# A change to a kernel

A Trainium2 kernel in raw Bass. Each change is traced through the code before it is run; then its result is given, and at the end why.

## The inputs

From the reference program:

~~~python
kernel_name = 'mk_audio_tower_d1_tok_audfeat256_r4_9af0e5'
~~~

The reference program's inputs, by name, type and shape:

~~~text
x: float32 [128, 125, 64]
L0_tok_w: float32 [5, 1, 64]
L0_tok_b: float32 [64]
L0_tok_gamma: float32 [64]
L0_tok_beta: float32 [64]
L0_tok_alpha: float32 [64]
L0_attn_A_log: float32 [16]
L0_attn_D_param: float32 [64]
L0_attn_scale: float32 [64]
L0_attn_W_dt: float32 [64, 64]
L0_attn_b_dt: float32 [64]
L0_attn_W_B: float32 [16, 64]
L0_attn_b_B: float32 [16]
L0_attn_W_C: float32 [16, 64]
L0_attn_b_C: float32 [16]
L0_ffn_Wr: float32 [64, 64]
L0_ffn_br: float32 [64]
L0_ffn_W1: float32 [64, 64, 128]
L0_ffn_b1: float32 [64, 128]
L0_ffn_W2: float32 [64, 128, 64]
L0_ffn_b2: float32 [64, 64]
~~~

## The kernel

This version passes the check below. Parts that the changes do not touch are left out, as marked.

~~~python
from contextlib import ExitStack
import concourse.bass as bass
from concourse import mybir
F32 = mybir.dt.float32
I32 = mybir.dt.int32
U32 = mybir.dt.uint32
U8 = mybir.dt.uint8
BF16 = mybir.dt.bfloat16
ALU = mybir.AluOpType
ACT = mybir.ActivationFunctionType
ET = mybir.EngineType
AX_X = mybir.AxisListType.X
P = 128
T_IN = 125
C = 64
TAPS = 5
L = 63
GL = 7
NG = L // GL
CHUNKS = 3
GPC = NG // CHUNKS
CL = GL * GPC
NGQ = 2
NGP = NG - NGQ
SL = 16
NSL = -(-L // SL)
PL = 8
NPL = -(-L // PL)
PUT = 3
PN = 2
N = 16
S = L + 1
DC = 16
NDC = C // DC
U = DC * S
BANK = 512
E = 64
HID = 128
TOK = P * L
ROW = 68
SHARES = ((0, 16), (16, 40), (40, L))
UNIT = 4
UNITS = [-(-(z - a + E // 2) // UNIT) for a, z in SHARES]
PAIRS = [UNIT * n for n in UNITS]
UROWS = 2 * UNIT * P
QG = 8
NQ = -(-L // QG)
QP = 2
OUTS = [(a, min(a + 8, 56)) for a in range(0, 56, 8)] + [(56, 60), (60, L)]
PARTS = ((0, 8), (8, 16), (16, 24), (24, 40), (40, L))
QN = 3
EPS_GN = 0.001
EPS_LN = 1e-05
DT_MIN = 1e-19
DT_RESTART = 1e18
NPROJ = C + 2 * N
H_CR, HCP_CR, ADD_CR, G_CR, H2_CR = 4, 4, 2, 1, 1
RING = 4
XRING = 8
WRING = XRING + 15
YRING = 4
LAG_H, LATE = 2, 4
STEPS = [-(-n // 2) for n in PAIRS]
PAIR0, UNIT0, STEP0 = ([sum(v[:h]) for h in range(len(SHARES) + 1)] for v in (PAIRS, UNITS, STEPS))
WROW = HID + C + 1
BLOCK = 4 * P * WROW
OUT = 2 * C
CQ = -(-L // 8)
IDS = 32
FIRST_STEP = 44
LAG = 16
EVERY = 2
GROUP_AT = {6: 3, 12: 4, 20: 5, 40: 6, 44: 7, 48: 8}
OFFSETS_AT = {26: 2, 52: 3}
STEP_AT = {d: (d - FIRST_STEP - LAG) * STEP0[-1] // 153 for d in range(FIRST_STEP + LAG + EVERY, FIRST_STEP + LAG + 154, EVERY)}
BIAS_AT = {212 + 3 * q: q + 1 for q in range(CQ)}
def slab(n):
    return slice(SL * n, min(SL * (n + 1), L))
def share_at(bounds, i):
    return [i < z for z in bounds[1:]].index(True)
def pairs_of(i):
    h = share_at(STEP0, i)
    d = i - STEP0[h]
    return range(PAIR0[h] + 2 * d, PAIR0[h] + min(2 * d + 2, PAIRS[h]))
def in_share(n):
    return n - PAIR0[share_at(PAIR0, n)]
def step_of(n):
    return STEP0[share_at(PAIR0, n)] + in_share(n) // 2
def eight(g):
    return slice(PL * g, min(PL * (g + 1), L))
def span_of(g):
    return slice(QG * g, min(QG * (g + 1), L))
def part_of(g):
    return [QG * g < z for a, z in PARTS].index(True)
def groups_of(h):
    a, z = SHARES[h]
    return range(a // QG, -(-z // QG))
def dve_rounds(steps):
    return steps + LATE - LAG_H
def unit_of(n):
    return UNIT0[share_at(PAIR0, n)] + in_share(n) // UNIT
class Chain:
    def __init__(self, eng, sem, at=0):
        self.eng, self.sem, self.at = eng, sem, at
    def link(self, ins):
        ins.then_inc(self.sem, 1)
        self.at = self.at + 1
        self.eng.wait_ge(self.sem, self.at)
def build(nc, x, w, b, gamma, beta, alpha, A_log, D_param, scale, W_dt, b_dt, W_B, b_B, W_C, b_C,
          Wr, br, W1, b1, W2, b2, out):
    sorted_rows, expert_out = ([nc.dram_tensor(f"{name}{k}", (UNITS[k] * UROWS, C), F32, kind="Internal").ap()
                                for k in range(len(SHARES))] for name in ("sorted_rows", "expert_out"))
    packed = nc.dram_tensor("packed", (E, P, WROW), F32, kind="Internal").ap()
    with ExitStack() as ctx:
        def sb(name, shape, dt=F32):
            return ctx.enter_context(nc.sbuf_tensor(name, shape, dt))
        def sem(name):
            return ctx.enter_context(nc.semaphore(name))
        XPAIRS = L + 2
        x_w1 = sb("x_w1", [P, XPAIRS * P])
        hg = sb("hg", [P, L, C])
        xp1 = sb("xp1", [P, L, ROW])
# ... lines 123 to 144 left out
        gn = sb("gn", [P, 6])
        pad_rows = sb("pad_rows", [P, 2 * UNIT * C])
        mx = sb("mx", [P, L, 8])
        mi = sb("mi", [P, L, 8], U32)
# ... lines 149 to 171 left out
        hh_flat = hh_ring[:, :, :].rearrange("p k n -> p (k n)")
        wtap = hh_ring[:, 4, BANK:BANK + TAPS * C].rearrange("p (k d) -> p k d", d=C)
        ctmp = hh_ring[:, 4, 0:GL * C].rearrange("p (l d) -> p l d", d=C)
        gtmp = hh_flat[:, 0:2 * SL * C].rearrange("p (k l d) -> p k l d", k=2, d=C)
        h_gamma = xt[:, 0:L * C].rearrange("p (l d) -> p l d", d=C)
        xn_flat = xp1[:, :, :].rearrange("p l r -> p (l r)")
        xn = xn_flat[:, 0:(L + 1) * C].rearrange("p (l d) -> p l d", d=C)
        uP = x_w1[:, 0:PUT * PL // 2 * P].rearrange("p (k n) -> p k n", k=PUT)
        w_flat = w_ring[:, :, :].rearrange("p k n -> p (k n)")
        tmp = xt[:, 0:C * S]
        tmp3 = tmp.rearrange("p (d s) -> p d s", s=S)
        dt3 = dt.rearrange("p (d s) -> p d s", s=S)
        one_hot = hh_flat[:, 0:L * E].bitcast(BF16).rearrange("p (c l e) -> p c l e", c=2, e=E)
        picked = w_flat[:, 0:2 * QG * E]
        row_i = w_flat[:, 2 * QG * E:2 * QG * E + 8 * L].bitcast(I32).rearrange("p (k c l) -> p k c l", k=4, c=2)
        nT = xt[:, 0:3 * BANK].rearrange("p (k n) -> p k n", k=3)
        comb = [v.rearrange("p (l e) -> p l e", e=E) for v in (us_lg[:, 0:(L + 1) * E], hh_flat[:, 0:(L + 1) * E])]
        cT = w_flat[:, 0:2 * BANK].rearrange("p (k n) -> p k n", k=2)
        o = XRING * 2 * WROW
        w_places = [v[:, 2 * WROW * k:2 * WROW * (k + 1)].rearrange("p (t n) -> p t n", t=2)
                    for v, count in ((x_w1, XRING), (dt_t, 10), (bc[:, :, :].rearrange("p n s -> p (n s)"), 5))
                    for k in range(count)]
        hc_ring = x_w1[:, o:o + 4 * U].rearrange("p (k n) -> p k n", k=4)
        rows_in = x_w1[:, o:o + RING * UNIT * P].rearrange("p (k q n) -> p k q n", k=RING, n=P)
        o += RING * UNIT * P
        xT_e = x_w1[:, o:o + 4 * P].rearrange("p (k q n) -> p k q n", k=2, n=P)
        o += 4 * P
        hT_e = x_w1[:, o:o + 8 * P].rearrange("p (k t q n) -> p k t q n", k=2, t=2, n=P)
        o += 8 * P
        y_e = x_w1[:, o:o + YRING * 4 * C].rearrange("p (k q t d) -> p k q t d", k=YRING, q=2, d=C)
        y1 = xt[:, 0:L * C].rearrange("p (l d) -> p l d", d=C)
        y2 = xt[:, L * C:2 * L * C].rearrange("p (l d) -> p l d", d=C)
        ps = ctx.enter_context(nc.psum_tensor("ps", [P, 8, BANK], F32))
        def banks(a, n):
            return ps[:, a:a + n, :].rearrange("p k n -> p (k n)")
        s_x = [sem(f"s_x{g}") for g in range(NG)]
        s_settled = sem("s_settled")
        s_xready = sem("s_xready")
        s_vecs = sem("s_vecs")
        s_wcol = sem("s_wcol")
        s_wproj = sem("s_wproj")
        s_moew = sem("s_moew")
        s_pack = sem("s_pack")
        s_padw = sem("s_padw")
        s_zero = sem("s_zero")
        s_pool = sem("s_pool")
        s_ident = sem("s_ident")
        s_consts = sem("s_consts")
        s_wconv = sem("s_wconv")
# ... lines 221 to 288 left out
        s_disp = [sem(f"s_disp{k}") for k in range(len(SHARES))]
        s_rows = [sem(f"s_rows{k}") for k in range(RING)]
        s_win = [sem(f"s_win{k}") for k in range(WRING)]
        s_pstep = sem("s_pstep")
        s_astep = sem("s_astep")
        s_dstep = sem("s_dstep")
        s_st = [sem(f"s_st{k}") for k in range(YRING)]
        s_yl = [[sem(f"s_yl{k}_{g}") for g in range(len(OUTS))] for k in range(2)]
        s_comb = sem("s_comb")
        s_cT = sem("s_cT")
        s_cTc = sem("s_cTc")
        s_cb = sem("s_cb")
        s_cbc = sem("s_cbc")
        s_b2 = sem("s_b2")
        s_fin = sem("s_fin")
        s_out = sem("s_out")
        def h_buf(k, n=1):
            return hh_ring[:, k % 4:k % 4 + n, :].rearrange("p k (d s) -> p k d s", s=S)[:, :, :, 1:S]
        def hc_buf(k, n=1):
            return hc_ring[:, k % 4:k % 4 + n, :].rearrange("p k (d s) -> p k d s", s=S)[:, :, :, 1:S]
        def w_buf(k, n=1):
            return w_ring[:, k % 4:k % 4 + n, :].rearrange("p k (d s) -> p k d s", s=S)[:, :, :, 1:S]
        def vec_of(k, n=1):
            return bc[:, k:k + n, 1:S].unsqueeze(2).broadcast_to([P, n, DC, L])
        def w_of(n):
            return w_places[n % WRING]
        def load_rows(eng, n):
            h = share_at(UNIT0, n)
            u = n - UNIT0[h]
            eng.dma_start(rows_in[:, n % RING].rearrange("p q n -> p (q n)"),
                          sorted_rows[h][u * UROWS:(u + 1) * UROWS, :].rearrange("(p t) r -> p (t r)", t=2 * UNIT)
                          ).then_inc(s_rows[n % RING], 16)
        def first_block(i):
            a = GL * (i + NGQ) + (i > 0)
            return a, GL * (i + NGQ + 1) + 1 - a
        def settle(eng):
            eng.sem_inc(s_settled, 1)
        def experts(engine, g):
            return nc.values_load_multi_w_load_instructions(te[0:1, bass.ds(g, IDS)], engines=[engine],
                                                            min_val=0, max_val=(E - 1) * BLOCK,
                                                            skip_runtime_bounds_check_because="te is a count of experts, "
                                                            "clamped to E - 1, times the bytes of a block")[1]
        block = ctx.enter_context(nc.Block())
        @block.sync
        def _(sp):
# ... lines 334 to 336 left out
            for g in range(NG):
                a, z = cut[g] * C, cut[g + 1] * C
                sp.dma_start(x_w1[:, P + a:P + z], flat[:, a:z]).then_inc(s_x[g], 16)
            for v in range(2):
                half = slice(v * C, (v + 1) * C)
                sp.dma_start(wst[0:C, half], W_dt).then_inc(s_wproj, 16)
                sp.dma_start(wst[C:C + N, half], W_B).then_inc(s_wproj, 16)
                sp.dma_start(wst[C + N:NPROJ, half], W_C).then_inc(s_wproj, 16)
            for g in range(NG):
                sp.wait_ge(s_x[g], 16)
                sp.sem_inc(s_xready, 1)
            sp.wait_ge(s_pool, 5)
            for k in range(len(SHARES)):
                sp.dma_start(sorted_rows[k].rearrange("(p j t) r -> p j (t r)", p=P, t=2 * UNIT),
                             pad_rows[:, :].unsqueeze(1).broadcast_to([P, UNITS[k], 2 * UNIT * C])
                             ).then_inc(s_padw, 16)
            sp.wait_ge(s_zero, 6)
# ... lines 354 to 358 left out
            sp.dma_start(packed[:, :, HID:HID + C], W2).then_inc(s_pack, 16)
            sp.dma_start(packed[:, :, HID + C:WROW], b1.unsqueeze(2), allow_slow_non_contiguous=True).then_inc(s_pack, 16)
            sp.wait_ge(s_zero, 7)
            for t in range(2):
                sp.dma_start(b2w[t * C:(t + 1) * C, t * C:(t + 1) * C], b2).then_inc(s_b2, 16)
            blocks = packed.rearrange("e p n -> (e p n)").bitcast(U8)
            def load_weights(h, q, es):
                n = PAIR0[h] + q
                if n >= WRING:
                    sp.wait_ge(s_dstep, dve_rounds(step_of(n - WRING) + 1))
                for t in range(2):
                    sp.dma_start(w_of(n)[:, t, :].bitcast(U8),
                                 blocks[bass.ds(es[t], BLOCK)].rearrange("(p n) -> p n", p=P)
                                 ).then_inc(s_win[n % WRING], 16)
# ... lines 373 to 386 left out
        def _(pool):
# ... lines 388 to 402 left out
            pool.memset(us3[:, :, 0:1], 0.0).then_inc(s_consts, 1)
            blocks = x_w1[:, :].rearrange("p (m h d) -> p m h d", h=2, d=C)
            def conv_here(g):
                a = GL * g
                y = hg[:, a:a + GL, :]
                for k in range(TAPS):
                    m = a + k // 2
                    out = y if k == 0 else ctmp
                    ch.link(pool.tensor_tensor(out, blocks[:, m:m + GL, k % 2, :],
                                               wtap[:, k:k + 1, :].broadcast_to([P, GL, C]), ALU.mult))
                    if k > 0:
                        ch.link(pool.tensor_tensor(y, y, ctmp, ALU.add))
                pool.wait_ge(s_vecs, 16 * 6)
                pool.tensor_tensor(y, y, vecs[:, 0:1, :].broadcast_to([P, GL, C]), ALU.add).then_inc(s_yq, 1)
            def by_gamma(g):
                span = slice(GL * g, GL * (g + 1))
                if g < NGQ:
                    pool.wait_ge(s_yq, g + 1)
                else:
                    pool.wait_ge(s_y, g + 1 - NGQ)
                pool.tensor_tensor(h_gamma[:, span, :], hg[:, span, :], vecs[:, 1:2, :].broadcast_to([P, GL, C]), ALU.mult
                                   ).then_inc(s_hgamma, 1)
# ... lines 425 to 431 left out
            def rest(n):
                m = slab(n)
                pool.wait_ge(s_neg, n + 1)
                pool.tensor_tensor(hg[:, m, :], hg[:, m, :], gtmp[:, n % 2, 0:m.stop - m.start, :], ALU.add
                                   ).then_inc(s_hn, 1)
            def normalise(g):
                m = slice(eight(g).stop - PN, eight(g).stop)
                scale, shift = (lsm[:, i, m].unsqueeze(2).broadcast_to([P, PN, C]) for i in (5, 6))
                pool.wait_ge(s_nm, PL * g // SL + 1)
                ch.link(pool.tensor_tensor(xn[:, m, :], hg[:, m, :], scale, ALU.mult))
                pool.tensor_tensor(xn[:, m, :], xn[:, m, :], shift, ALU.add).then_inc(s_lnq, 1)
            def scaled(n):
                m = slab(n)
                pool.wait_ge(s_ln, min(2 * n + 2, NPL))
                pool.wait_ge(s_lnq, min(2 * n + 2, NPL))
                pool.tensor_tensor(us3[:, :, 1 + m.start:1 + m.stop], xn[:, m, :].rearrange("p l d -> p d l"),
                                   vecs[:, 5, :].unsqueeze(2).broadcast_to([P, C, m.stop - m.start]), ALU.mult
                                   ).then_inc(s_us, 1)
# ... lines 450 to 467 left out
            def inverse_times_u(c):
                span = slice(c * U, (c + 1) * U)
                pool.wait_ge(s_newton, c)
                pool.tensor_tensor(up[:, span], tmp[:, span], us_lg[:, span], ALU.mult).then_inc(s_up, 1)
            def make_w(c, k):
                if k == 0:
                    pool.wait_ge(s_up, c + 1)
                pool.wait_ge(s_h, c * N + k - 2 + H_CR)
                settle(pool)
                pool.tensor_tensor(w_buf(k, 2), up3[:, bass.ds(c * DC, DC), 1:S].unsqueeze(1).broadcast_to([P, 2, DC, L]),
                                   vec_of(k, 2), ALU.mult).then_inc(s_w, 2)
            def times_c(c, k, n):
                pool.wait_ge(s_h, c * N + k + n + H_CR)
                pool.wait_ge(s_add, c * (N + 1) + k - 1 + ADD_CR)
                pool.tensor_tensor(hc_buf(k, n), h_buf(k, n), vec_of(N + k, n), ALU.mult).then_inc(s_hcp, n)
            def chunk(c, last):
                for k in range(0, N, 2):
                    if k + 4 < N:
                        make_w(c, k + 4)
                    elif not last:
                        make_w(c + 1, k + 4 - N)
                    times_c(c, k, 1 if last and k + 2 == N else 2)
# ... lines 490 to 501 left out
            def normalise2(g):
                m = slice(span_of(g).stop - QN, span_of(g).stop)
                scale, shift = (lsm[:, i, m].unsqueeze(2).broadcast_to([P, QN, C]) for i in (5, 6))
                pool.wait_ge(s_nmr, part_of(g) + 1)
                ch.link(pool.tensor_tensor(xn[:, m, :], hg[:, m, :], scale, ALU.mult))
                pool.tensor_tensor(xn[:, m, :], xn[:, m, :], shift, ALU.add).then_inc(s_ln2q, 1)
# ... lines 508 to 510 left out
            def keep_pace(d):
                if d in GROUP_AT:
                    pool.wait_ge(s_hot, GROUP_AT[d])
                if d in OFFSETS_AT:
                    pool.wait_ge(s_off, OFFSETS_AT[d])
                if d in STEP_AT:
                    pool.wait_ge(s_pstep, STEP_AT[d] + LATE)
                if d in BIAS_AT:
                    pool.wait_ge(s_cbc, BIAS_AT[d])
            def send(h, g):
                for c in range(2):
                    for l in range(span_of(g).start, span_of(g).stop):
                        keep_pace(2 * span_of(g).start + c * (span_of(g).stop - span_of(g).start) + l - span_of(g).start)
                        pool.indirect_dma_start(
                            out=sorted_rows[h], out_offset=bass.IndirectOffsetOnAxis(ap=slot_i[:, c, l:l + 1], axis=0),
                            in_=xn[:, l, :], in_offset=None).then_inc(s_disp[h], 16)
# ... lines 527 to 547 left out
        def _(pe):
            def x_transposes(i):
                a, n = first_block(i)
                pe.wait_ge(s_xready, i + NGQ + 1)
                t = banks(2 * (i % 3), 2)
                for j in range(n):
                    last = pe.transpose(t[:, j * P:(j + 1) * P], x_w1[:, (a + j) * P:(a + j + 1) * P], ident[:, :])
                last.then_inc(s_xT, 1)
            def conv(i):
                g = i + NGQ
                o = ps[:, 6 + i % 2, :]
                for j in range(GL + 2):
                    lo, hi = max(j - 2, 0), min(j, GL - 1)
                    m = lo - (j - 2)
                    last = pe.matmul(o[:, lo * C:(hi + 1) * C], xt[:, (GL * g + j) * P:(GL * g + j + 1) * P],
                                     wconv[:, m:m + hi - lo + 1, :],
                                     start=(j == 0), stop=(j == GL + 1), skip_group_check=True)
                last.then_inc(s_conv, 1)
# ... lines 566 to 584 left out
            def project(g):
                pe.wait_ge(s_uTc, g + 1)
                if g >= 2:
                    pe.wait_ge(s_projc, g - 1)
                for j in range(PL // 2):
                    a = NPROJ * 2 * (j % 2)
                    last = pe.matmul(ps[:, 4 + 2 * (g % 2) + j // 2, a:a + 2 * NPROJ], uP[:, g % PUT, j * P:(j + 1) * P],
                                     wcat[:, :], start=True, stop=True)
                last.then_inc(s_proj, 1)
# ... lines 594 to 606 left out
            def ssm_sums(c, last):
                pe.wait_ge(s_h2, c + H2_CR)
                half = DC // 2
                for k in range(-1, N - 1 if last else N):
# ... lines 611 to 619 left out
                    if k < 0:
                        for i in range(2):
                            pe.matmul(ps[:, i, :].rearrange("p (d s) -> p d s", s=S)[:, :, 1:S], ident[:, :],
                                      hg[:, :, bass.ds(c * DC + i * half, half)].rearrange("p l d -> p d l"),
                                      start=False, stop=False, skip_group_check=True)
            with pe.Fori(0, NDC - 1) as c:
                ssm_sums(c, False)
            ssm_sums(NDC - 1, True)
            pe.wait_ge(s_moew, 16 * 3)
            pe.wait_ge(s_h2, NDC - 1 + len(PARTS) + H2_CR)
            def logits_of(g):
                n = span_of(g).stop - QG * g
                if g >= 1:
                    pe.wait_ge(s_lgc, g)
                pe.matmul(ps[:, 2, 0:n * E], ones[0:1, :], br_b[0:1, :].unsqueeze(1).broadcast_to([1, n, E]),
                          start=True, stop=False, skip_group_check=True)
                pe.wait_ge(s_uTc, NPL + g + 1)
                for j in range(-(-n // 2)):
                    a, z = j * P, min((j + 1) * P, n * E)
                    last = pe.matmul(ps[:, 2, a:z], nT[:, g % 3, a:a + P], wr[:, 0:z - a],
                                     start=False, stop=True, skip_group_check=True)
                last.then_inc(s_lg, 1)
            def transposes_of(g):
                pe.wait_ge(s_ln2, g + 1)
                pe.wait_ge(s_ln2q, min(g + 1, QP))
                for j in range(QG // 2):
                    l = QG * g + 2 * j
                    last = pe.transpose(ps[:, 0, j * P:(j + 1) * P], xn[:, l:l + 2, :].rearrange("p l d -> p (l d)"),
                                        ident[:, :])
                last.then_inc(s_uT, 1)
            same, below, every = (squares[:, k, :] for k in range(3))
            counted, totals = ps[:, 3, 0:2 * E], ps[:, 2, 0:E]
            def totals_of(h):
                g = groups_of(h)[-1]
                pe.wait_ge(s_hot, g + 1)
                pe.wait_ge(s_cntc, g)
                pe.matmul(totals, every, counts[:, (g - 1) % 2, E:2 * E], start=True, stop=False, skip_group_check=True)
                for c in range(2):
                    for l in range(span_of(g).start, span_of(g).stop):
                        last = pe.matmul(totals, every, one_hot[:, c, l, :], start=False, stop=(c == 1),
                                         skip_group_check=True)
                last.then_inc(s_tot, 1)
            def counts_of(h, g):
# ... lines 663 to 667 left out
                if not begins:
                    pe.matmul(counted, same, counts[:, (g - 1) % 2, E:2 * E].unsqueeze(1).broadcast_to([P, 2, E]),
                              start=True, stop=False, skip_group_check=True)
                for l in range(v.start, v.stop):
                    last = pe.matmul(counted, same, one_hot[:, 0, l:l + 1, :].broadcast_to([P, 2, E]),
                                     start=(begins and l == v.start), stop=False, skip_group_check=True)
                if not ends:
                    for l in range(v.start, v.stop):
                        last = pe.matmul(counted[:, E:2 * E], same, one_hot[:, 1, l, :], start=False, stop=True,
                                         skip_group_check=True)
                last.then_inc(s_cnt, 1)
            def ranks_of(h, g):
# ... lines 680 to 683 left out
                for c in range(2):
                    r = ps[:, 4 + 2 * (g % 2) + c, 0:n * E]
                    pe.matmul(r, below, one_hot[:, c, v, :], start=True, stop=False, skip_group_check=True)
                    for j in range(n - 1):
                        pe.matmul(r[:, (j + 1) * E:n * E], every,
                                  one_hot[:, c, v.start + j:v.start + j + 1, :].broadcast_to([P, n - 1 - j, E]),
                                  start=False, stop=False, skip_group_check=True)
                    if c == 0 and g == groups_of(h)[0]:
                        continue
# ... lines 693 to 695 left out
                    pe.matmul(r, every, past.unsqueeze(1).broadcast_to([P, n, E]), start=False, stop=False,
                              skip_group_check=True)
            def offsets_of(h, g):
                n = span_of(g).stop - QG * g
                pe.wait_ge(s_off, h + 1)
                for c in range(2):
                    last = pe.matmul(ps[:, 4 + 2 * (g % 2) + c, 0:n * E], per_tile[0:1, :],
                                     first_tile[0:1, :].unsqueeze(1).broadcast_to([1, n, E]),
                                     start=False, stop=True, skip_group_check=True)
                last.then_inc(s_rank, 1)
            def tiles_of(h):
                pe.wait_ge(s_te, h + 1)
                pe.transpose(ps[0:1, 3, 2 * E:2 * E + P], tile_e[:, h:h + 1], ident[:, :]).then_inc(s_teT, 1)
# ... lines 709 to 723 left out
                for g in gs[:-1]:
                    offsets_of(h, g)
                ranks_of(h, gs[-1])
                offsets_of(h, gs[-1])
                if h + 1 < len(SHARES):
                    for g in (gs[-1] + 1, gs[-1] + 2):
                        transposes_of(g)
                        logits_of(g)
                        if g == gs[-1] + 1:
                            tiles_of(h)
                else:
                    tiles_of(h)
            pe.wait_ge(s_tei, len(SHARES))
            def rows_T(i):
                for j, n in enumerate(pairs_of(i)):
                    u = unit_of(n)
                    if in_share(n) % UNIT == 0:
                        pe.wait_ge(s_rows[u % RING], 16 * (u // RING + 1))
                    last = pe.transpose(ps[:, i % 2, j * P:(j + 1) * P], rows_in[:, u % RING, in_share(n) % UNIT, :],
                                        ident[:, :])
                return last
            def hidden(i):
                for n in pairs_of(i):
                    pe.wait_ge(s_win[n % WRING], 32 * (n // WRING + 1))
                for j, n in enumerate(pairs_of(i)):
                    for t in range(2):
                        last = pe.matmul(ps[:, 2 + 2 * (i % 2) + t, j * P:(j + 1) * P],
                                         w_of(n)[t * C:(t + 1) * C, t, 0:HID],
                                         xT_e[t * C:(t + 1) * C, i % 2, j, :], start=True, stop=True)
                return last
            def outputs(i):
                for j, n in enumerate(pairs_of(i)):
                    for t in range(2):
                        last = pe.matmul(ps[:, 6 + i % 2, (2 * j + t) * OUT:(2 * j + t + 1) * OUT], hT_e[:, i % 2, t, j, :],
                                         w_of(n)[:, t, HID + C - OUT:HID + C], start=True, stop=True)
                return last
            for k in range(STEP0[-1] + LATE):
                if k >= LAG_H:
                    pe.wait_ge(s_astep, k - LAG_H + 1)
                if k >= LATE:
                    pe.wait_ge(s_dstep, k - 2 * LAG_H + 1)
                    last = outputs(k - LATE)
                if LAG_H <= k < STEP0[-1] + LAG_H:
                    last = hidden(k - LAG_H)
                if k < STEP0[-1]:
                    last = rows_T(k)
                last.then_inc(s_pstep, 1)
            pe.wait_ge(s_b2, 32)
            pe.wait_ge(s_dstep, dve_rounds(STEP0[-1]))
            def bias_of(q):
                pe.wait_ge(s_cTc, q + 1)
                if q >= 2:
                    pe.wait_ge(s_cbc, q - 1)
                for j in range(4):
                    last = pe.matmul(ps[:, 4 + q % 2, j * P:(j + 1) * P], cT[:, q % 2, j * P:(j + 1) * P], b2w[:, :],
                                     start=True, stop=True)
                last.then_inc(s_cb, 1)
            for q in range(CQ):
# ... lines 782 to 792 left out
        def _(act):
# ... lines 794 to 808 left out
            for i in range(NGP):
                a, n = first_block(i)
                act.wait_ge(s_xT, i + 1)
                act.activation(xt[:, a * P:(a + n) * P], banks(2 * (i % 3), 2)[:, 0:n * P], ACT.Copy).then_inc(s_xTc, 1)
            act.wait_ge(s_wT, 1)
            act.wait_ge(s_zero, 5)
            for v in range(2):
                half = slice(v * C, (v + 1) * C)
                act.activation(wcat[half, v * NPROJ:(v + 1) * NPROJ], ps[half, 0, 0:NPROJ], ACT.Copy).then_inc(s_wcat, 1)
            act.wait_ge(s_gnvar, 1)
            act.activation(gn[:, 2:3], gn[:, 1:2], ACT.Sqrt, bias=eps[:, 0:1]).then_inc(s_gnsd, 1)
            def deviation(n):
                act.wait_ge(s_var, n + 1)
                act.activation(lsm[:, 4, slab(n)], lsm[:, 3, slab(n)], ACT.Sqrt, scale=1.0 / C, bias=eps[:, 1:2]
                               ).then_inc(s_sd, 1)
            def normalise(g):
                act.wait_ge(s_nm, PL * g // SL + 1)
                for l in range(PL * g, eight(g).stop - PN):
                    last = act.activation(xn[:, l, :], hg[:, l, :], ACT.Identity, scale=lsm[:, 5, l:l + 1],
                                          bias=lsm[:, 6, l:l + 1])
                last.then_inc(s_ln, 1)
            def uP_copy(g):
                act.wait_ge(s_uT, g + 1)
                if g >= PUT:
                    act.wait_ge(s_proj, g - PUT + 1)
                act.activation(uP[:, g % PUT, :], ps[:, g % 2, :], ACT.Copy).then_inc(s_uTc, 1)
            deviation(0)
            normalise(0)
# ... lines 837 to 859 left out
            def log_of_sum(c):
                act.activation(r0[c], parts[c][0], ACT.Ln, bias=eps[:, 2:3]).then_inc(s_lnp, 1)
            def estimate(c):
                t, d = parts[c]
                act.wait_ge(s_dt, c + 1)
                ch.link(act.activation(t, d, ACT.Ln))
                act.activation(r0[c], t, ACT.Exp, scale=-1.0).then_inc(s_r0, 1)
# ... lines 867 to 873 left out
            def sum_out(c):
                act.wait_ge(s_add, (c + 1) * (N + 1) + ADD_CR)
                settle(act)
                act.activation(hg[:, :, bass.ds(c * DC, DC)].rearrange("p l d -> p d l"),
                               banks(0, 2).rearrange("p (d s) -> p d s", s=S)[:, :, 1:S], ACT.Copy
                               ).then_inc(s_h2, 1)
            def skip(c, j):
                d = c * DC + j
                act.activation(hh_ring[:, 4, j * S:(j + 1) * S], us3[:, d, :], ACT.Copy, scale=vecs[:, 4, d:d + 1]
                               ).then_inc(s_skip, 1)
            def exps(c, behind):
# ... lines 885 to 912 left out
            def std(c):
                span = slice(*PARTS[c])
                act.wait_ge(s_stat, c + 1)
                act.activation(lsm[:, 4, span], lsm[:, 3, span], ACT.Sqrt, scale=1.0 / C, bias=eps[:, 1:2]
                               ).then_inc(s_std, 1)
            def norm(g):
                act.wait_ge(s_nmr, part_of(g) + 1)
                for l in range(QG * g, span_of(g).stop - (QN if g < QP else 0)):
                    last = act.activation(xn[:, l, :], hg[:, l, :], ACT.Identity, scale=lsm[:, 5, l:l + 1],
                                          bias=lsm[:, 6, l:l + 1])
                last.then_inc(s_ln2, 1)
            def nT_copy(g):
                act.wait_ge(s_uT, NPL + g + 1)
                if g >= 3:
                    act.wait_ge(s_lg, g - 2)
                act.activation(nT[:, g % 3, :], ps[:, 0, :], ACT.Copy).then_inc(s_uTc, 1)
            def logits_copy(g):
                n = span_of(g).stop - QG * g
                act.wait_ge(s_lg, g + 1)
                act.activation(logits[:, span_of(g), :], ps[:, 2, 0:n * E].rearrange("p (l e) -> p l e", e=E),
                               ACT.Copy).then_inc(s_lgc, 1)
            def counts_copy(g, n):
                act.wait_ge(s_cnt, g + 1)
                act.activation(counts[:, g % 2, 0:n * E], ps[:, 3, 0:n * E], ACT.Copy).then_inc(s_cntc, 1)
            std(0)
            norm(0)
# ... lines 939 to 951 left out
                    counts_copy(g, 2)
                    if g + 2 <= gs[-1]:
                        nT_copy(g + 2)
                        logits_copy(g + 2)
                counts_copy(gs[-1], 1)
                if h + 1 < len(SHARES):
                    std(3 + h)
                    if h > 0:
                        norm(gs[-1] + 1)
                    nT_copy(gs[-1] + 1)
                    logits_copy(gs[-1] + 1)
                    norm(gs[-1] + 2)
                    nT_copy(gs[-1] + 2)
                    logits_copy(gs[-1] + 2)
            act.wait_ge(s_ediff, 1)
            act.activation(top[:, 1, :], top[:, 0, :], ACT.Exp).then_inc(s_eexp, 1)
            def xT_copy(i):
                m = len(pairs_of(i))
                return act.activation(xT_e[:, i % 2, 0:m, :].rearrange("p q n -> p (q n)"), ps[:, i % 2, 0:m * P], ACT.Copy)
            def relu_A(i):
                for j, n in enumerate(pairs_of(i)):
                    last = act.activation(hT_e[:, i % 2, 0, j, :], ps[:, 2 + 2 * (i % 2), j * P:(j + 1) * P], ACT.Relu,
                                          bias=w_of(n)[:, 0, HID + C:WROW])
                return last
            def store(i):
                q, m = in_share(pairs_of(i)[0]), len(pairs_of(i))
                act.wait_ge(s_dstep, dve_rounds(i + 1))
                rows = expert_out[share_at(STEP0, i)].rearrange("(u p t) d -> u p t d", p=P, t=2 * UNIT)
                act.dma_start(rows[q // UNIT, :, 2 * (q % UNIT):2 * (q % UNIT) + 2 * m, :],
                              y_e[:, i % YRING, 0:m].rearrange("p q t d -> p (q t) d")).then_inc(s_st[i % YRING], 16)
            def rows_of_unit(u):
                if u in UNIT0:
                    h = UNIT0.index(u)
                    act.wait_ge(s_disp[h], 16 * 2 * (SHARES[h][1] - SHARES[h][0]))
                load_rows(act, u)
            def next_rows(i):
                d = i + 1
                u = d // (UNIT // 2) - 1 + RING
                if d % (UNIT // 2) == 0 and u < UNIT0[-1]:
                    rows_of_unit(u)
            for v in range(RING):
                rows_of_unit(v)
            for k in range(STEP0[-1] + LAG_H):
                act.wait_ge(s_pstep, k + 1)
                if k < STEP0[-1]:
                    last = xT_copy(k)
                if k >= LAG_H:
                    last = relu_A(k - LAG_H)
                last.then_inc(s_astep, 1)
                if k < STEP0[-1]:
                    next_rows(k)
                if k > LATE:
                    store(k - LATE - 1)
            for i in range(STEP0[-1] + LAG_H - LATE - 1, STEP0[-1]):
                store(i)
            for q in range(CQ):
                act.wait_ge(s_cT, q + 1)
                if q >= 2:
                    act.wait_ge(s_cb, q - 1)
                act.activation(cT[:, q % 2, :], ps[:, q % 2, :], ACT.Copy).then_inc(s_cTc, 1)
        @block.vector
        def _(dve):
            ch = Chain(dve, s_dve)
            dve.memset(x_w1[:, 0:P], 0.0).then_inc(s_zero, 1)
            dve.memset(xt[:, 0:P], 0.0).then_inc(s_zero, 1)
            dve.memset(xt[:, (L + 1) * P:(L + 2) * P], 0.0).then_inc(s_zero, 1)
            dve.memset(x_w1[:, P + T_IN * C:(L + 2) * P], 0.0).then_inc(s_zero, 1)
            dve.memset(wcat[:, :], 0.0).then_inc(s_zero, 1)
            dve.memset(wr[:, :], 0.0).then_inc(s_zero, 1)
# ... lines 1021 to 1031 left out
            ch.link(dve.memset(xn[:, L, :], 0.0))
            ch.link(dve.memset(w_flat.rearrange("p (k s) -> p k s", s=S)[:, :, 0:1], 0.0))
            dve.wait_ge(s_wcol, 16 * 5)
            dve.wait_ge(s_pool, 4)
# ... lines 1036 to 1065 left out
            def group_norm(n):
                m, w = slab(n), slab(n).stop - slab(n).start
                h, t = hg[:, m, :], gtmp[:, n % 2, 0:w, :]
                dve.wait_ge(s_hgamma, -(-m.stop // GL))
                ch.link(dve.scalar_tensor_tensor(out=h, in0=h_gamma[:, m, :], scalar=gn[:, 3:4],
                                                 in1=neg_v.broadcast_to([P, w, C]), op0=ALU.mult, op1=ALU.subtract))
                if n >= 2:
                    dve.wait_ge(s_hn, n - 1)
                dve.scalar_tensor_tensor(out=t, in0=h, scalar=0.0, in1=alpha_1.broadcast_to([P, w, C]),
                                         op0=ALU.min, op1=ALU.mult).then_inc(s_neg, 1)
# ... lines 1076 to 1091 left out
            def factors(n):
                m = slab(n)
                dve.wait_ge(s_sd, n + 1)
                ch.link(dve.reciprocal(lsm[:, 5, m], lsm[:, 4, m]))
                dve.scalar_tensor_tensor(out=lsm[:, 6, m], in0=both[:, m, 0], scalar=-0.5, in1=lsm[:, 5, m],
                                         op0=ALU.mult, op1=ALU.mult).then_inc(s_nm, 1)
# ... lines 1098 to 1114 left out
            def magnitudes(n):
                m = slab(n)
                dve.wait_ge(s_dve, ch.at)
                cols = slice(1 + m.start, 1 + m.stop)
                dve.tensor_scalar(tmp3[:, :, cols].bitcast(U32), dt3[:, :, cols].bitcast(U32), 1, 1,
                                  ALU.logical_shift_left, ALU.logical_shift_right).then_inc(s_abs, 1)
# ... lines 1121 to 1144 left out
            def delta(c):
                d = parts[c][1]
                dve.wait_ge(s_lnp, c + 1)
                dve.scalar_tensor_tensor(out=d, in0=d, scalar=DT_MIN, in1=banks(6 - 2 * c, 2), op0=ALU.max, op1=ALU.add
                                         ).then_inc(s_dt, 1)
            def newton(c):
                t, d, v, u = parts[c]
                r = banks(6 - 2 * c, 2)
                dve.wait_ge(s_dt, c + 1)
                dve.wait_ge(s_r0, c + 1)
                ch.link(dve.tensor_tensor(t, d, r, ALU.mult))
                if c == 0:
                    ch.link(dve.scalar_tensor_tensor(out=r, in0=t, scalar=-2.0, in1=r, op0=ALU.add, op1=ALU.mult))
                    dve.tensor_tensor(v, r, u, ALU.mult).then_inc(s_up, 1)
                else:
                    dve.scalar_tensor_tensor(out=t, in0=t, scalar=-2.0, in1=r, op0=ALU.add, op1=ALU.mult
                                             ).then_inc(s_newton, 1)
# ... lines 1162 to 1166 left out
            def body(v):
                return v.rearrange("p (d s) -> p d s", s=S)[:, :, 1:S]
            def times_tanh(i, k):
                wv = body(w_ring[:, k % 4, :])
                dve.wait_ge(s_w, i + 1)
                dve.wait_ge(s_th, i + 1)
                dve.tensor_tensor(wv, body(banks(6, 2)), wv, ALU.mult).then_inc(s_g, 1)
            def times_c(c, k):
                dve.wait_ge(s_h, c * N + k + 1 + H_CR)
                dve.wait_ge(s_add, c * (N + 1) + k - 1 + ADD_CR)
                dve.tensor_tensor(hc_buf(k), h_buf(k), vec_of(N + k), ALU.mult).then_inc(s_hcv, 1)
# ... lines 1178 to 1200 left out
            def sum_of(c):
                a, z = PARTS[c]
                dve.tensor_tensor(hg[:, a:z, (NDC - 1) * DC:C].rearrange("p l d -> p d l"),
                                  banks(0, 2).rearrange("p (d s) -> p d s", s=S)[:, :, 1 + a:1 + z],
                                  body(hc_ring[:, (N - 1) % 4, :])[:, :, a:z], ALU.add).then_inc(s_h2, 1)
            def stats_of(c):
                positions_of(c)
                variance_of(c)
            def positions_of(c):
                a, z = PARTS[c]
                dve.wait_ge(s_h2, NDC - 1 + c + 1 + H2_CR)
                for l in range(a, z):
                    last = dve.bn_stats(lstat[:, l, :], hg[:, l, :])
                last.then_inc(s_dve, 1)
                ch.at = ch.at + 1
            def variance_of(c):
                dve.wait_ge(s_dve, ch.at)
                span = slice(*PARTS[c])
                even, odd = lstat[:, span, 1], lstat[:, span, 4]
                dve.tensor_tensor(lsm[:, 0, span], even, odd, ALU.add)
                dve.tensor_tensor(lsm[:, 2, span], lstat[:, span, 2], lstat[:, span, 5], ALU.add)
                ch.link(dve.tensor_tensor(lsm[:, 1, span], even, odd, ALU.subtract))
                ch.link(dve.scalar_tensor_tensor(out=lsm[:, 1, span], in0=lsm[:, 1, span], scalar=C / 4.0,
                                                 in1=lsm[:, 1, span], op0=ALU.mult, op1=ALU.mult))
                dve.tensor_tensor(lsm[:, 3, span], lsm[:, 1, span], lsm[:, 2, span], ALU.add).then_inc(s_stat, 1)
            def scales_of(c):
                span = slice(*PARTS[c])
                dve.wait_ge(s_std, c + 1)
                ch.link(dve.reciprocal(lsm[:, 5, span], lsm[:, 4, span]))
                dve.scalar_tensor_tensor(out=lsm[:, 6, span], in0=lsm[:, 0, span], scalar=-0.5, in1=lsm[:, 5, span],
                                         op0=ALU.mult, op1=ALU.mult).then_inc(s_nmr, 1)
# ... lines 1232 to 1266 left out
            def offsets_of(h):
                dve.wait_ge(s_tot, h + 1)
                ch.link(dve.tensor_scalar(small_i[:, :], ps[:, 2, 0:E], float(P - 1), None, ALU.add))
                ch.link(dve.tensor_scalar(small_i[:, :], small_i[:, :], P.bit_length() - 1, None,
                                          ALU.logical_shift_right))
                ch.link(dve.tensor_copy(tiles, small_i[:, :]))
                ch.link(dve.tensor_tensor_scan(ends, tiles, zero, 0.0, ALU.add, ALU.add))
                dve.tensor_tensor(first_tile[:, :], ends, tiles, ALU.subtract).then_inc(s_off, 1)
            def slots_of(g):
                v = span_of(g)
                n = v.stop - v.start
                b = 4 + 2 * (g % 2)
                dve.wait_ge(s_rank, g + 1)
                if g >= 1:
                    dve.wait_ge(s_dve, ch.at)
                m = picked[:, 0:2 * n * E].rearrange("p (c l e) -> p c l e", c=2, e=E)
                dve.tensor_tensor(m, ps[:, b:b + 2, 0:n * E].rearrange("p c (l e) -> p c l e", e=E),
                                  one_hot[:, :, v, :], ALU.mult).then_inc(s_pick, 1)
                dve.wait_ge(s_pick, g + 1)
                ch.link(dve.tensor_reduce(top[:, 6:8, v], m, AX_X, ALU.add))
            def rows_of(a, z):
                i = row_i[:, :, :, a:z]
                ch.link(dve.tensor_copy(i[:, 0], top[:, 6:8, a:z]))
                dve.tensor_scalar(i[:, 1], i[:, 0], 7, 2 * UNIT - 1, ALU.logical_shift_right, ALU.bitwise_and)
                dve.tensor_scalar(i[:, 2], i[:, 0], P - 1, 3, ALU.bitwise_and, ALU.logical_shift_left)
                ch.link(dve.tensor_scalar(i[:, 3], i[:, 0], 10, 10, ALU.logical_shift_right, ALU.logical_shift_left))
                ch.link(dve.tensor_tensor(i[:, 1], i[:, 1], i[:, 2], ALU.bitwise_or))
                dve.tensor_tensor(slot_i[:, :, a:z], i[:, 1], i[:, 3], ALU.bitwise_or).then_inc(s_slot, 1)
            def tiles_of(h):
                ch.link(dve.tensor_scalar(under, ends, tile_no[:, 0:1], None, ALU.is_le))
                dve.tensor_reduce(tile_e[:, h:h + 1], under, AX_X, ALU.add).then_inc(s_te, 1)
                dve.wait_ge(s_teT, h + 1)
                dve.tensor_scalar(te[:, h * P:(h + 1) * P], ps[0:1, 3, 2 * E:2 * E + P], float(E - 1), float(BLOCK),
                                  ALU.min, ALU.mult).then_inc(s_tei, 1)
# ... lines 1301 to 1317 left out
            for g in groups_of(1):
                slots_of(g)
            rows_of(*SHARES[1])
            tiles_of(1)
            for g in groups_of(2):
                choose(g)
            dve.tensor_tensor(top[:, 0, :], mx[:, :, 1], mx[:, :, 0], ALU.subtract).then_inc(s_ediff, 1)
            offsets_of(2)
            for g in groups_of(2):
                slots_of(g)
            rows_of(*SHARES[2])
            tiles_of(2)
            dve.wait_ge(s_eexp, 1)
            ch.link(dve.tensor_scalar(top[:, 4, :], top[:, 1, :], 1.0, None, ALU.add))
            ch.link(dve.reciprocal(top[:, 5, :], top[:, 4, :]))
            ch.link(dve.tensor_tensor(gate2[:, :], top[:, 1, :], top[:, 5, :], ALU.mult))
            def relu_B(i):
                for j, n in enumerate(pairs_of(i)):
                    last = dve.tensor_scalar(hT_e[:, i % 2, 1, j, :], ps[:, 3 + 2 * (i % 2), j * P:(j + 1) * P],
                                             w_of(n)[:, 1, HID + C:WROW], 0.0, ALU.add, ALU.max)
                return last
            def y_copy(i):
                m = len(pairs_of(i))
                if i >= YRING:
                    dve.wait_ge(s_st[i % YRING], 16 * (i // YRING))
                return dve.tensor_copy(y_e[:, i % YRING, 0:m].rearrange("p q t d -> p (q t) d"),
                                       ps[:, 6 + i % 2, 0:2 * m * OUT].rearrange("p (q d) -> p q d", d=OUT)[:, :, OUT - C:OUT])
            gates = (top[:, 5, :], gate2[:, :])
            def gates_at(l):
                for k in range(2):
                    last = dve.tensor_scalar(comb[k][:, l, :], iota_e[:, :], top[:, 2 + k, l:l + 1], gates[k][:, l:l + 1],
                                             ALU.is_equal, ALU.mult)
                if l % 8 == 7 or l + 1 == L:
                    last.then_inc(s_dve, 1)
                    ch.at = ch.at + 1
            def both_gates(q):
                span = slice(8 * q, 8 * (q + 1))
                dve.wait_ge(s_dve, ch.at)
                dve.tensor_tensor(comb[0][:, span, :], comb[0][:, span, :], comb[1][:, span, :], ALU.add
                                  ).then_inc(s_comb, 1)
            for k in range(2):
                ch.link(dve.memset(comb[k][:, L, :], 0.0))
            for k in range(LAG_H, STEP0[-1] + LATE):
                dve.wait_ge(s_pstep, k + 1)
                if k < STEP0[-1] + LAG_H:
                    last = relu_B(k - LAG_H)
                if k >= LATE:
                    last = y_copy(k - LATE)
                last.then_inc(s_dstep, 1)
                i = k - LAG_H
                if i > 0 and i % 8 == 0 and i // 8 <= CQ:
                    both_gates(i // 8 - 1)
                if i < L:
                    gates_at(i)
            def gate_rows(k, g):
                span, n = slice(*OUTS[g]), OUTS[g][1] - OUTS[g][0]
                y = (y1, y2)[k]
                dve.wait_ge(s_yl[k][g], 16 * n)
                ch.link(dve.tensor_tensor(y[:, span, :], y[:, span, :],
                                          gates[k][:, span].unsqueeze(2).broadcast_to([P, n, C]), ALU.mult))
                return dve.tensor_tensor(hg[:, span, :], hg[:, span, :], y[:, span, :], ALU.add)
# ... lines 1379 to 1387 left out
_INS = ["x", "L0_tok_w", "L0_tok_b", "L0_tok_gamma", "L0_tok_beta", "L0_tok_alpha", "L0_attn_A_log",
# ... lines 1389 to 1391 left out
def kernel(**inputs):
# ... lines 1393 to 1398 left out
    for name in _INS:
        a = _np.ascontiguousarray(inputs[name])
        arrays[f"in_{name}"] = a
        args.append(nc.dram_tensor(f"in_{name}", a.shape, _mybir.dt.from_np(a.dtype), kind="ExternalInput").ap())
    args.append(nc.dram_tensor("out_dram", (P, L, C), F32, kind="ExternalOutput").ap())
# ... lines 1404 to 1407 left out
~~~

## The check

Each version is built for the chip and then run in the instruction-level simulator with its race detector on. The run must end, and the outputs must be finite and agree with the reference within bounds. A version can fail by a data race, a semaphore race, a deadlock, NaN or inf, wrong values, a read of memory that it has not written, or a refusal by the build. The simulator fills memory that was never written with NaN and refuses most reads of bytes that still belong to an earlier tile. The race detector takes semaphore waits and drains, with what follows from them, as order. Queue order serves between TensorE's matmuls and transposes, except in the row-tile case below; on another engine it does not order a compute instruction's write after an earlier compute instruction's read, whatever the distance. It also counts as data races, when nothing orders them, two engines on one PSUM bank and 32-partition quadrant, reads included; two matmuls from different row tiles of one tiling mode into one bank and quadrant; and two Pool instructions in which different Q7 cores both read or both write the same 16 partitions, the cores being counted from each operand's start partition. A wait on an engine's compute instruction covers its earlier compute instructions. Most reads of SBUF or PSUM bytes last written under another tensor's name are refused, padding included.

## Change 1, to the kernel above

~~~diff
--- before.py
+++ after.py
@@ -56,15 +56,16 @@
 NPROJ = C + 2 * N
 H_CR, HCP_CR, ADD_CR, G_CR, H2_CR = 4, 4, 2, 1, 1
 RING = 4
-XRING = 8
+XRING = 10
 WRING = XRING + 15
 YRING = 4
-LAG_H, LATE = 2, 4
+DEPTH = 4
+LAG_H, LATE = DEPTH, 2 * DEPTH
 STEPS = [-(-n // 2) for n in PAIRS]
 PAIR0, UNIT0, STEP0 = ([sum(v[:h]) for h in range(len(SHARES) + 1)] for v in (PAIRS, UNITS, STEPS))
 WROW = HID + C + 1
 BLOCK = 4 * P * WROW
-OUT = 2 * C
+OUT = C
 CQ = -(-L // 8)
 IDS = 32
 FIRST_STEP = 44
@@ -194,11 +195,11 @@
         hc_ring = x_w1[:, o:o + 4 * U].rearrange("p (k n) -> p k n", k=4)
         rows_in = x_w1[:, o:o + RING * UNIT * P].rearrange("p (k q n) -> p k q n", k=RING, n=P)
         o += RING * UNIT * P
-        xT_e = x_w1[:, o:o + 4 * P].rearrange("p (k q n) -> p k q n", k=2, n=P)
-        o += 4 * P
-        hT_e = x_w1[:, o:o + 8 * P].rearrange("p (k t q n) -> p k t q n", k=2, t=2, n=P)
-        o += 8 * P
+        xT_e = x_w1[:, o:o + 2 * DEPTH * P].rearrange("p (k q n) -> p k q n", k=DEPTH, n=P)
+        o += 2 * DEPTH * P
         y_e = x_w1[:, o:o + YRING * 4 * C].rearrange("p (k q t d) -> p k q t d", k=YRING, q=2, d=C)
+        o = 3 * BANK
+        hT_e = w_flat[:, o:o + 4 * DEPTH * P].rearrange("p (k t q n) -> p k t q n", k=DEPTH, t=2, n=P)
         y1 = xt[:, 0:L * C].rearrange("p (l d) -> p l d", d=C)
         y2 = xt[:, L * C:2 * L * C].rearrange("p (l d) -> p l d", d=C)
         ps = ctx.enter_context(nc.psum_tensor("ps", [P, 8, BANK], F32))
@@ -310,6 +311,14 @@
             return w_ring[:, k % 4:k % 4 + n, :].rearrange("p k (d s) -> p k d s", s=S)[:, :, :, 1:S]
         def vec_of(k, n=1):
             return bc[:, k:k + n, 1:S].unsqueeze(2).broadcast_to([P, n, DC, L])
+        def half(i):
+            return i // 2 % 2 * 2 * P
+        def rows_home(i, j, n=1):
+            return ps[:, i % 2, half(i) + j * P:half(i) + (j + n) * P]
+        def hidden_home(i, t, j):
+            return ps[:, 2 + 2 * (i % 2) + t, half(i) + j * P:half(i) + (j + 1) * P]
+        def outputs_home(i, a, z):
+            return ps[:, 6 + i % 2, half(i) + a * OUT:half(i) + z * OUT]
         def w_of(n):
             return w_places[n % WRING]
         def load_rows(eng, n):
@@ -739,7 +748,7 @@
                     u = unit_of(n)
                     if in_share(n) % UNIT == 0:
                         pe.wait_ge(s_rows[u % RING], 16 * (u // RING + 1))
-                    last = pe.transpose(ps[:, i % 2, j * P:(j + 1) * P], rows_in[:, u % RING, in_share(n) % UNIT, :],
+                    last = pe.transpose(rows_home(i, j), rows_in[:, u % RING, in_share(n) % UNIT, :],
                                         ident[:, :])
                 return last
             def hidden(i):
@@ -747,14 +756,14 @@
                     pe.wait_ge(s_win[n % WRING], 32 * (n // WRING + 1))
                 for j, n in enumerate(pairs_of(i)):
                     for t in range(2):
-                        last = pe.matmul(ps[:, 2 + 2 * (i % 2) + t, j * P:(j + 1) * P],
+                        last = pe.matmul(hidden_home(i, t, j),
                                          w_of(n)[t * C:(t + 1) * C, t, 0:HID],
-                                         xT_e[t * C:(t + 1) * C, i % 2, j, :], start=True, stop=True)
+                                         xT_e[t * C:(t + 1) * C, i % DEPTH, j, :], start=True, stop=True)
                 return last
             def outputs(i):
                 for j, n in enumerate(pairs_of(i)):
                     for t in range(2):
-                        last = pe.matmul(ps[:, 6 + i % 2, (2 * j + t) * OUT:(2 * j + t + 1) * OUT], hT_e[:, i % 2, t, j, :],
+                        last = pe.matmul(outputs_home(i, 2 * j + t, 2 * j + t + 1), hT_e[:, i % DEPTH, t, j, :],
                                          w_of(n)[:, t, HID + C - OUT:HID + C], start=True, stop=True)
                 return last
             for k in range(STEP0[-1] + LATE):
@@ -967,10 +976,10 @@
             act.activation(top[:, 1, :], top[:, 0, :], ACT.Exp).then_inc(s_eexp, 1)
             def xT_copy(i):
                 m = len(pairs_of(i))
-                return act.activation(xT_e[:, i % 2, 0:m, :].rearrange("p q n -> p (q n)"), ps[:, i % 2, 0:m * P], ACT.Copy)
+                return act.activation(xT_e[:, i % DEPTH, 0:m, :].rearrange("p q n -> p (q n)"), rows_home(i, 0, m), ACT.Copy)
             def relu_A(i):
                 for j, n in enumerate(pairs_of(i)):
-                    last = act.activation(hT_e[:, i % 2, 0, j, :], ps[:, 2 + 2 * (i % 2), j * P:(j + 1) * P], ACT.Relu,
+                    last = act.activation(hT_e[:, i % DEPTH, 0, j, :], hidden_home(i, 0, j), ACT.Relu,
                                           bias=w_of(n)[:, 0, HID + C:WROW])
                 return last
             def store(i):
@@ -1333,7 +1342,7 @@
             ch.link(dve.tensor_tensor(gate2[:, :], top[:, 1, :], top[:, 5, :], ALU.mult))
             def relu_B(i):
                 for j, n in enumerate(pairs_of(i)):
-                    last = dve.tensor_scalar(hT_e[:, i % 2, 1, j, :], ps[:, 3 + 2 * (i % 2), j * P:(j + 1) * P],
+                    last = dve.tensor_scalar(hT_e[:, i % DEPTH, 1, j, :], hidden_home(i, 1, j),
                                              w_of(n)[:, 1, HID + C:WROW], 0.0, ALU.add, ALU.max)
                 return last
             def y_copy(i):
@@ -1341,7 +1350,7 @@
                 if i >= YRING:
                     dve.wait_ge(s_st[i % YRING], 16 * (i // YRING))
                 return dve.tensor_copy(y_e[:, i % YRING, 0:m].rearrange("p q t d -> p (q t) d"),
-                                       ps[:, 6 + i % 2, 0:2 * m * OUT].rearrange("p (q d) -> p q d", d=OUT)[:, :, OUT - C:OUT])
+                                       outputs_home(i, 0, 2 * m).rearrange("p (q d) -> p q d", d=OUT)[:, :, OUT - C:OUT])
             gates = (top[:, 5, :], gate2[:, :])
             def gates_at(l):
                 for k in range(2):
~~~

### Trace

1. The hunks in order:
   - Constants: `XRING` 8 to 10, so `WRING` is 25. `DEPTH = 4`, so `LAG_H, LATE` go from 2, 4 to 4, 8. `OUT` goes from 128 to 64.
   - Views: `hc_ring` and `rows_in` start later in `x_w1`; `xT_e` gets 4 slots; `y_e` moves; `hT_e` gets 4 slots and moves to `w_flat` at 1536.
   - Helpers: `half`, `rows_home` (banks 0, 1), `hidden_home` (banks 2 to 5), `outputs_home` (banks 6, 7).
   - PE: `rows_T`, `hidden` and `outputs` use the helpers and `i % DEPTH`.
   - ACT: `xT_copy` and `relu_A` do too.
   - DVE: `relu_B` and `y_copy` do too.

2. Sizes. `x_w1` has 65 * 128 = 8320 columns. The weight places take 10 * 386 = 3860. `rows_in` ends at 5908, `xT_e` at 6932 and `y_e` at 7956. `hc_ring` ends at 3860 + 4096 = 7956. All fit, and places 8 and 9 (3088 to 3860) no longer meet the moved `hc_ring`. In `w_flat`, `picked` ends at 1024 and `row_i` at 1024 + 504 = 1528, while `cT` ends at 1024. `hT_e` covers 1536 to 3584. The declaration of `w_ring` is not printed, but `w_buf` indexes `k % 4` slots of `U` = 1024, so 4096 columns are implied. The views do not overlap where lifetimes do.

3. Trips. `UNITS` = 12, 14, 14; `PAIRS` = 48, 56, 56; `STEPS` = 24, 28, 28; `STEP0[-1]` = 80. Every step has two pairs. PE runs k = 0..87, ACT k = 0..83, and DVE k = 4..87, which is 84 rounds. `dve_rounds(80)` = 84 agrees.

4. Are the produced data ready? `hidden(i)` runs at PE k = i + 4 after `pe.wait_ge(s_astep, k - LAG_H + 1)`, value i + 1, which is signalled after `xT_copy(i)`. `outputs(i)` runs at k = i + 8 after `s_astep` i + 5, which is the ACT round of `relu_A(i)`, and after `s_dstep` k - 7 = i + 1, which is `relu_B(i)`. In the last trip, k = 87, the waits are 84 and 80, and both are reachable. Read after write is ordered.

5. Are the SBUF slots reused safely? `xT_copy(i)` overwrites the slot read by `hidden(i - 4)`, issued at PE k = i; ACT waits `s_pstep` i + 1. `relu_A(i)`, at ACT k = i + 4, overwrites the slot read by `outputs(i - 4)`, issued at PE k = i + 4; ACT waits i + 5. DVE's `relu_B(i)` waits the same count. These close.

6. Weights, stores and pace. `load_weights` for n waits `dve_rounds(step + 1)` = step + 5, and `y_copy(step)` signals exactly step + 5. `store(j)` is issued at ACT k = j + 9, after `s_dstep` j + 5. `y_copy(j + 4)`, at DVE k = j + 12, waits for that store. Nothing ACT needs to reach round j + 9 depends on that copy, so there is no cycle. The tail starts at `store(79 - 4)` = 75, and the loop ended with 83 - 9 = 74. In `keep_pace`, d = 78 waits for `s_pstep` 9 + 8 = 17, which needs only `s_astep` 13. ACT first stops for `s_disp[1]` in `next_rows(17)`, after `s_astep` 18. At d = 124 the wait is 33 + 8 = 41. ACT stops for `s_disp[2]` at `next_rows(45)`. No deadlock shows.

7. `OUT = C`: `w_of(n)[:, t, HID + C - OUT:HID + C]` is the W2 block, columns 128 to 192. `y_copy` takes `OUT - C:OUT` = 0:64. `outputs_home(i, 0, 4)` spans 256 columns from 0 or 256, inside a 512-column bank. The two row tiles of `hidden` still go to separate banks, through `+ t`. The name `half` is also assigned as a slice inside the engine functions, but the helpers resolve it in `build`, so there is no clash.

8. PSUM reuse by address. `half(i)` = 0, 0, 256, 256, 0 for i = 0..4, and the bank is `i % 2`. Step 4 reuses the bytes of step 0. At PE k = 4 the wait is `s_astep >= 1`, so `xT_copy(0)` is done. By bytes it closes.

9. PSUM reuse by bank. Is `rows_T(2)` ordered after `xT_copy(0)`?
   - `rows_T(2)` writes `ps[:, 0, 256:512]` over all 128 partitions. `xT_copy(0)` reads `ps[:, 0, 0:256]` over the same partitions on ACT.
   - At k = 2 the guard `if k >= LAG_H` is false, so there is no `s_astep` wait. The only wait is `s_rows[1] >= 16` for unit 1, because in_share(4) % 4 == 0. That load is issued by `rows_of_unit(1)` in `for v in range(RING)`, ahead of every `xT_copy` on ACT.
   - ACT's read needs only `s_pstep >= 1`, which PE signals after `rows_T(0)`. Nothing places the read before PE's step 2, nor after it.
   
   So a TensorE write and a ScalarE read of bank 0, in all four quadrants, are unordered. The Trainium skill's PSUM page says that two engines on one bank and quadrant collide even at disjoint columns, with no arbitration, so the guard must be by bank and quadrant rather than by address.

10. Does a later wait repair it in steady state? At k = 20, PE waits `s_astep >= 17`, which covers `xT_copy(16)`. `rows_T(20)` writes bank 0, and so does the step-18 buffer, whose `xT_copy(18)` signals only 19. The DVE wait, `s_dstep >= 13`, covers DVE rounds up to k = 16 and says nothing of ACT round 18. Unit 10 serves steps 20 and 21, and its load is issued by `next_rows(13)`. It is too early to cover copy 18. With `LAG_H` = 2 the wait was k - 1, which covered copy k - 2. That distance is what the new lag removed.

11. The other homes. `hidden(i)` at PE k = i + 4 has waited only for `s_astep` i + 1. `relu_A(i - 2)` reads bank 2 + 2 * (i % 2) and signals i + 3, so it is unordered. `relu_B(i - 2)` on bank 3 + 2 * (i % 2) signals `s_dstep` i - 1. PE's wait at k = i + 4 is i - 3 when k >= 8, so that is unordered as well. `outputs(i)` waits `s_dstep` i + 1, while `y_copy(i - 2)` on bank 6 + i % 2 signals i + 3. It has the same fault. ACT with DVE is apart here, since they read banks of different t.

12. Ranking. The bank conflict is met first at expert step 2, on bank 0, and it does not rest on data or on an omitted line. Shapes, space, counts and values otherwise check out, and no stall was found before that point. Some helper bodies are only partly printed (`counts_of`, `ranks_of` and others), but none of them stands between `rows_T(0)` and `rows_T(2)`. The forecast is a data race, of the PSUM bank kind: the buffers were doubled by halves of a bank while the waits were loosened to a distance of four steps.

Verdict before the run: it fails with a data race (chance of passing: 4 in 100).

### Result

The version failed with a data race.

~~~text
PsumBankConflict: PSUM bank conflict (core 0): Activation READ(ps) and the earlier PE WRITE(ps) both use PSUM bank 0, partitions 0-31, and nothing orders them: the earlier instruction is PE instruction #713 and engine Activation is only synchronized with PE instructions through #709.
Prior Instruction I-3368 :  PE Matmult out=[dt.float32@ps_set+384:[[4096, 128], [1, 128]]] in=[dt.float32@ident_set:[[128, 128], [1, 128]], dt.float32@x_w1_set+4500:[[8320, 128], [1, 128]]] start_tensor_calc=True stop_tensor_calc=True is_transpose=True tile_size=(128, 128) tile_position=(0, 0)  update:S[s_pstep]++1
Current Instruction I-5376 : ACT Activation wait:S[s_pstep]>=1 out=[dt.float32@x_w1_set+5908:[[8320, 128], [1, 256]]] in=[dt.float32@ps_set:[[4096, 128], [1, 256]], 0, 1, 0] func=ActivationFunctionType.Copy  update:S[s_astep]++1
~~~

## Trying a fix

Step 9 found it: #713 is the second transpose of `rows_T(2)`, at `ps` + 384; `xT_copy(0)` reads columns 0 to 256 for `xT_e` + 5908, ordered only through #709. Step 11's homes share it, so a repair needs four bank pairs, one reader engine per bank.

~~~diff
--- before.py
+++ after.py
@@ -312,12 +312,10 @@
         def vec_of(k, n=1):
             return bc[:, k:k + n, 1:S].unsqueeze(2).broadcast_to([P, n, DC, L])
-        def half(i):
-            return i // 2 % 2 * 2 * P
         def rows_home(i, j, n=1):
-            return ps[:, i % 2, half(i) + j * P:half(i) + (j + n) * P]
+            return ps[:, 2 * (i % DEPTH), j * P:(j + n) * P]
         def hidden_home(i, t, j):
-            return ps[:, 2 + 2 * (i % 2) + t, half(i) + j * P:half(i) + (j + 1) * P]
+            return ps[:, 2 * (i % DEPTH) + t, (2 + j) * P:(3 + j) * P]
         def outputs_home(i, a, z):
-            return ps[:, 6 + i % 2, half(i) + a * OUT:half(i) + z * OUT]
+            return ps[:, 2 * (i % DEPTH) + 1, a * OUT:z * OUT]
         def w_of(n):
             return w_places[n % WRING]
~~~

Round k now writes only banks 2 * (k % 4) and the next. ACT reads the even one, DVE the odd one, and the existing waits cover both readers' rounds k - 4. Each bank holds two 256-column halves, and the two row tiles stay in banks of different parity. Risks are full-array and 64-row matmuls sharing a bank, earlier users of banks 4 and 6, now reached at steps 2 and 3, and left-out weight loads. `s_tei` should order the earlier users, so passing is likely. Chance of passing: 82 in 100.

The patched version passed the check.

The pass confirms that the new homes cure the fault and that neither the shared full-array and 64-row banks nor the earlier users of banks 4 and 6 raise another; it was not run on a chip. The cause's "a repair needs four bank pairs" is too strong: on the failing version's banks, waits of `k - 1` on `s_astep` from round 2 on, capped at ACT's 84 rounds, and of `k - 5` on `s_dstep` from round 6 on would order the readers, at the cost of looseness. Without the cap PE would wait for 85 and 86 in rounds 86 and 87, which ACT never signals. The patch adds no wait and keeps `DEPTH` and both lags.

## Why change 1 failed

The deciding rule is in the skill's PSUM page and in the check: two engines on one bank and 32-partition quadrant must be ordered, even at disjoint columns. In the first kernel, `LAG_H` = 2 made PE's waits k - 1 and k - 3, which covered both readers' rounds k - 2.

On a chip, accesses that overlap in time raise `PSUM_COLLISION`, and the reader mostly gets wrong data. Whether they overlap was not run.

The trace in hindsight. The forecast of a data race was right, and step 9 decided it.

Step 6 is false where it says that `s_pstep` 17 "needs only `s_astep` 13"; PE round 16 also waits for `s_dstep` >= 9, and for rows and weights. `STEPS` of 24, 28, 28 in step 3 and the `xT_e` start at 5908 in step 2 recompute.

The failing run does not test the conflicts of step 11 on the `hidden` and `outputs` banks; from the code they are real, and the patched version has none of them. Its pass, with the same lags, supports step 6 on the absence of a deadlock. Step 2 rested on an unprinted `w_ring` declaration.

To carry over. When a change deepens a software pipeline and relaxes its semaphore waits, check that each PSUM bank and 32-partition quadrant, not just each column range, is reused no sooner than the waits cover. Splitting a bank by columns adds no buffer between two engines.
